# A change to a kernel

A Trainium2 kernel in raw Bass. Each change is traced through the code before it is run; then its result is given, and at the end why.

## The inputs

From the reference program:

~~~python
kernel_name = 'mk_adj_resnorm_d2_adj_r2_8d173a'
~~~

The reference program's inputs, by name, type and shape:

~~~text
x: float32 [64, 128, 256]
adj: int32 [128, 128]
L0_gnn_W_heads: float32 [4, 256, 256]
L0_gnn_a_heads: float32 [4, 512]
L0_gnn_W_out: float32 [1024, 256]
L0_gnn_a_out: float32 [512]
L0_gnn_w1: float32 [256, 256]
L0_gnn_b1: float32 [256]
L0_gnn_w2: float32 [256, 256]
L0_gnn_b2: float32 [256]
L0_gnn_ln_gamma: float32 [256]
L0_gnn_ln_beta: float32 [256]
L1_gnn_Wq: float32 [256, 256]
L1_gnn_bq: float32 [256]
L1_gnn_Wk: float32 [256, 256]
L1_gnn_bk: float32 [256]
L1_gnn_Wv: float32 [256, 256]
L1_gnn_bv: float32 [256]
L1_gnn_Wo: float32 [256, 256]
L1_gnn_bo: float32 [256]
~~~

## The kernel

This version passes the check below. Parts that the changes do not touch are left out, as marked.

~~~python
from contextlib import ExitStack
import concourse.bass as bass
from concourse import mybir
F32 = mybir.dt.float32
F32R = mybir.dt.float32r
BF16 = mybir.dt.bfloat16
I32 = mybir.dt.int32
ALU = mybir.AluOpType
ACT = mybir.ActivationFunctionType
AX = mybir.AxisListType.X
P = 128
F = 256
KC = F // P
G = 2
HA = 4
O1 = HA * F
K1 = O1 // P
HM = 8
DH = F // HM
RT = P // DH
OB = HM // RT
MASKED = -1e11
SLOPE = 0.01
EPS = 1e-5
LAGS = {"X": 0, "A": 1, "B": 2, "D": 3, "C": 4, "E": 5}
LOW = 32
PRODUCTS = [
# ... lines 28 to 39 left out
PLACE = {product: place for product, place, _, _ in PRODUCTS}
class Count:
    def __init__(self, base, step=0, turn=None):
        self.base, self.step, self.turn = base, step, turn
    def first(self, n):
        return self.turn is None and self.base == n
    def plus(self, n):
        return Count(self.base + n, self.step, self.turn)
    def times(self, n):
        return Count(self.base * n, self.step * n, self.turn)
    def half(self):
        return Count(self.base // 2, self.step // 2, self.turn)
    def value(self):
        return self.base if self.turn is None else self.turn * self.step + self.base
def build(nc, x, xT, adj, W_heads, W_headsT, a_heads, W_out, W_outT, a_out, w1, b1, w2, b2, ln_gamma, ln_beta,
          WqT, bq, WkT, bk, WvT, bv, WoT, bo, eye, pick, pick2, out):
    NB = x.shape[0]
    NG = NB // G
    FULL = LAGS["E"] + 3
    TURNS = (NG - FULL) // 2
# ... lines 60 to 62 left out
    with ExitStack() as ctx:
        def sb(name, shape, dt=F32):
            return ctx.enter_context(nc.sbuf_tensor(name, shape, dt))
        def parts(name, shape):
            return [sb(name + "_high", shape, F32R), sb(name + "_low", shape, F32R)]
        wh_w = parts("wh_w", [P, KC, O1])
        wf_w = parts("wf_w", [P, KC, P])
        wo_w = parts("wo_w", [P, K1, F + 2])
# ... lines 71 to 76 left out
        ident = sb("ident", [P, P])
        ident_r = sb("ident_r", [P, P], F32R)
        ident_b = sb("ident_b", [P, P], BF16)
        mask4 = sb("mask4", [P, 4, P], BF16)
        pick_r = sb("pick_r", [LOW + 2 * HA, 2 * HA, P], F32R)
        pick2_f = sb("pick2_f", [4, 2, P])
        pick2_r = sb("pick2_r", [4, 2, P], F32R)
        ones_r = sb("ones_r", [P, P], F32R)
        colsum = sb("colsum", [P, F + 2])
# ... lines 86 to 90 left out
        b1_c = sb("b1_c", [P, KC])
# ... lines 92 to 95 left out
        x_in = sb("x_in", [P, 2, KC * G * P])
        x_t = parts("x_t", [P, KC, G, P])
# ... lines 98 to 104 left out
        gat_e = sb("gat_e", [P, G, O1])
# ... lines 106 to 110 left out
        add2_p = sb("add2_p", [P, G, P])
# ... lines 112 to 139 left out
        qk_p = sb("qk_p", [P, RT, OB, G, P])
        qk_max = sb("qk_max", [P, RT, OB * G])
        qk_pt = sb("qk_pt", [P, RT, OB, G, P])
# ... lines 143 to 149 left out
        out_s = sb("out_s", [P, 2, G, F])
        stage_w = wh[:].rearrange("p b n -> p (b n)")
        stage_wo = shared[:].rearrange("p (k n) -> p k n", k=K1)
        stage_s = qk_p[:].rearrange("p a b c d -> p (a b c d)")
        stage_s2 = qk_pt[:].rearrange("p a b c d -> p (a b c d)")
        stage_wt = gat_g[:].rearrange("p b n -> p (b n)").rearrange("p (h oc c) -> p h oc c", h=HA, oc=KC)
        stage_wot = gat_e[:].rearrange("p b n -> p (b n)").rearrange("p (oc k) -> p oc k", oc=KC)
        ones = y[:, 0, 0:P]
        pick_f = add_p[0:LOW + 2 * HA].rearrange("p h b m -> p (h b) m")
        adj_s = sb("adj_s", [P, P], I32)
        a_cols = sb("a_cols", [P, HA, KC, 2])
        ao_cols = sb("ao_cols", [P, KC, 2])
        stage_f = sb("stage_f", [P, KC, P])
        small_w = [(w1, w1_w), (w2, w2_w), (WqT, wq_w), (WkT, wk_w), (WvT, wv_w), (WoT, wp_w)]
        small_all = 16 * (len(small_w) + 8)
        def small_stage(i):
            s = stage_s if i < 4 else stage_s2
            i %= 4
            return s[:, i * KC * F:(i + 1) * KC * F].rearrange("p (k n) -> p k n", k=KC)
        bank = {"d0": ctx.enter_context(nc.psum_tensor("d0", [P, 1024], F32)),
                "d1": ctx.enter_context(nc.psum_tensor("d1", [P, 1024], F32))}
        for name in ("b4", "b5", "b6", "b7"):
            bank[name] = ctx.enter_context(nc.psum_tensor(name, [P, 512], F32))
        def at(product):
            return bank[PLACE[product]]
        by_name = {}
        def sems(names):
            new = {n: ctx.enter_context(nc.semaphore(n)) for n in names.split()}
            by_name.update(new)
            return new
        pe_done = sems("ffn1_done f_t_done qk_scores_done_0 qk_scores_done_1 ffn2_done add_scores_done_0 "
                    "add_scores_done_1 wh2_done_0 wh2_done_1 wh_done_0 wh_done_1 f2_t_done add2_scores_done "
                    "p2_t_done qk_probs_t_done_0 qk_probs_t_done_1 p_t_done_0 p_t_done_1 x1_t_done gat2_done "
                    "mha_done_0 mha_done_1 gat_done_0 gat_done_1 q_done k_done mha_t_done v_done proj_done")
        act_done = sems("x_t_high hid_ready f_t_high qk_exp_0 qk_exp_1 add_exp wh_ready_0 wh_ready_1 add2_exp "
                     "p2_t_ready qk_pt_ready_0 qk_pt_ready_1 p_t_ready_0 p_t_ready_1 x1_t_high gat2_exp gat2_high "
                     "slope_0 slope_1 slope2 gat_exp_0 gat_exp_1 q_ready k_ready mha_t_high")
        dve_done = sems("x_t_low hid_high hid_low f_t_low qk_max_0 qk_max_1 qk_sub_0 qk_sub_1 y_ready y_stats y_mv "
                     "leaky_0 leaky_1 add_max_ready add_sub y_scaled y_added y1_stats y1_mv wh2_ready_0 wh2_ready_1 "
                     "f2_high f2_low add_sum_ready add_rec_ready add_norm x1_ready f2_t_ready leaky2 "
                     "add2_max_ready add2_sub add2_sum_ready add2_rec_ready add2_norm x1_t_low gat2_ready "
                     "gat2_low mha_rec_0 mha_rec_1 mha_ready_0 mha_ready_1 gat_ready_0 gat_ready_1 gat_high_0 "
                     "gat_high_1 mha_t_low v_ready y2_ready y2_stats y2_mv out_ready")
        pool_done = sems("xb_ready vare_ready rstd_ready vare1_ready rstd1_ready vare2_ready rstd2_ready x1b_ready "
                      "gat_low_0 gat_low_1")
        x_landed = [ctx.enter_context(nc.semaphore(f"x_landed_{i}")) for i in range(2)]
        xres_landed = [ctx.enter_context(nc.semaphore(f"xres_landed_{i}")) for i in range(2)]
        stored = [ctx.enter_context(nc.semaphore(f"stored_{i}")) for i in range(2)]
        prepared = sems("heads_t_landed heads_landed masks_landed out_landed small_landed pool_constants head_scores "
                        "head_scores_copied wf_high wf_parts idents_ready mask_ready wh_high wh_low out_scores "
                        "out_scores_copied wo_high wo_parts ones_ready sums_done b1_ready small_high small_low")
        def flat(t, names):
            return t.rearrange(f"p {names} -> p ({names})")
        block = ctx.enter_context(nc.Block())
        def iterations(eng, body):
            def one(it):
                g = {s: it.plus(-lag) for s, lag in LAGS.items()}
                live = {s for s, c in g.items() if it.turn is not None or 0 <= c.base < NG}
                body(g, live, it)
            for i in range(FULL):
                one(Count(i))
            with eng.Fori(0, TURNS) as turn:
                for u in range(2):
                    one(Count(FULL + u, 2, turn))
            for i in range(NG, NG + LAGS["E"]):
                one(Count(i))
        @block.sync
        def _(sp):
            sp.dma_start(stage_wt, W_headsT).then_inc(prepared["heads_t_landed"], 16)
            for kc in range(KC):
                sp.dma_start(stage_w.rearrange("p (k h o) -> p k h o", k=KC, h=HA)[:, kc],
                             W_heads.rearrange("h (k p) o -> k p h o", k=KC)[kc]).then_inc(prepared["heads_landed"], 16)
            def body(g, live, it):
                if it.first(1):
                    sp.dma_start(stage_wot, W_outT).then_inc(prepared["out_landed"], 16)
                    sp.dma_start(stage_wo[:, :, 0:F], W_out.rearrange("(k p) n -> p k n", p=P))\
                        .then_inc(prepared["out_landed"], 16)
                if it.first(2):
                    for i, (w, _) in enumerate(small_w):
                        sp.dma_start(small_stage(i), w.rearrange("(k p) n -> p k n", p=P))\
                            .then_inc(prepared["small_landed"], 16)
                    for dst, src in ((gamma_r, ln_gamma), (beta_r, ln_beta), (b2_r, b2), (bv_r, bv), (bo_r, bo)):
                        sp.dma_start(dst[:], src.rearrange("(a o) -> a o", a=1).broadcast_to([P, F]))\
                            .then_inc(prepared["small_landed"], 16)
                    for dst, src in ((b1_c, b1), (bq_c, bq), (bk_c, bk)):
                        sp.dma_start(dst[:], src).then_inc(prepared["small_landed"], 16)
                if "X" in live:
                    par = g["X"].base % 2
                    if g["X"].base >= 2:
                        sp.wait_ge(dve_done["x_t_low"], g["X"].plus(-1).value())
                    sp.dma_start(x_in[:, par], xT[:, g["X"].value()]).then_inc(x_landed[par], 16)
                if "B" in live:
                    par = g["B"].base % 2
                    if g["B"].base >= 2:
                        sp.wait_ge(pool_done["xb_ready"], g["B"].plus(-1).value())
                    sp.dma_start(x_res[:, par], x_groups[:, g["B"].value()]).then_inc(xres_landed[par], 16)
                if "E" in live:
                    par = g["E"].base % 2
                    sp.wait_ge(dve_done["out_ready"], g["E"].plus(1).value())
                    sp.dma_start(out_groups[:, g["E"].value()], out_s[:, par]).then_inc(stored[par], 16)
            iterations(sp, body)
            for par in range(2):
                sp.wait_ge(stored[par], 16 * (NG // 2))
        @block.tensor
        def _(pe):
            def read(product, it):
                ring = [p for p in PRODUCTS if p[1] == PLACE[product]]
                here = [p[0] for p in ring].index(product)
                for back in range(1, 8 * len(ring)):
                    _, _, stage, last_read = ring[(here - back) % len(ring)]
                    before = it.plus((here - back) // len(ring) - LAGS[stage])
                    if it.turn is not None or 0 <= before.base < NG:
                        return by_name[last_read], before.plus(1).value()
                return prepared["wf_parts"], 1
# ... lines 264 to 271 left out
            def split_product(dst, lhs, rhs):
                n = len(lhs[0])
                for k in range(n):
                    for i, (a, b) in enumerate(((0, 0), (0, 1), (1, 0))):
                        mm = pe.matmul(dst, lhs[a][k], rhs[b][k], start=(k == 0 and i == 0),
                                       stop=(k == n - 1 and i == 2))
                return mm
            def chunks(pair, index):
                return [[index(t, k) for k in range(KC)] for t in pair]
            def body(g, live, it):
                X, A, B, D, C = [stage in live for stage in "XABDC"]
                n_x, n_a, n_b, n_d, n_c = [g[stage].plus(1).value() for stage in "XABDC"]
                if it.first(1):
                    pe.wait_ge(prepared["idents_ready"], 5)
                    pe.wait_ge(prepared["mask_ready"], 1)
                if it.first(2):
                    pe.wait_ge(prepared["wo_parts"], 1)
                    pe.wait_ge(prepared["out_scores_copied"], 1)
                    for part in wo_w:
                        for k in range(K1):
                            mm = pe.matmul(bank["b5"][:, 0:F + 2], ones_r[:], part[:, k, :], start=(k == 0 and part is wo_w[0]),
                                           stop=(k == K1 - 1 and part is wo_w[1]))
                    mm.then_inc(prepared["sums_done"], 1)
                    pe.wait_ge(prepared["small_landed"], small_all)
                    pe.wait_ge(act_done["p_t_ready_0"], 1)
                    for fc in range(KC):
                        for oc in range(KC):
                            mm = pe.matmul(bank["b4"][:, fc:fc + 1], small_stage(0)[:, oc, fc * P:(fc + 1) * P],
                                           ones[:, 0:1], start=(oc == 0), stop=(oc == KC - 1))
                    mm.then_inc(prepared["sums_done"], 1)
                    pe.wait_ge(prepared["b1_ready"], 1)
                if it.first(3):
                    pe.wait_ge(prepared["small_low"], len(small_w))
                    pe.wait_ge(prepared["pool_constants"], 5)
                if A:
                    pe.wait_ge(dve_done["f_t_low"], n_a)
# ... lines 308 to 349 left out
                def wh2_product(b):
                    pe.wait_ge(*read(f"wh2_{b}", it))
                    ps = at(f"wh2_{b}")
                    pe.wait_ge(dve_done[f"gat_high_{b}"], n_b)
                    pe.wait_ge(pool_done[f"gat_low_{b}"], n_b)
                    mm = split_product(ps[:, 0:F + 2], [[t[:, b, k, :] for k in range(K1)] for t in gat_gp],
                                       [[t[:, k, :] for k in range(K1)] for t in wo_w])
                    mm.then_inc(pe_done[f"wh2_done_{b}"], 1)
# ... lines 358 to 374 left out
                def wh_product(b):
                    pe.wait_ge(*read(f"wh_{b}", it))
                    ps = at(f"wh_{b}")
                    for half in range(2):
                        cols = slice(half * 512, (half + 1) * 512)
                        mm = split_product(ps[:, cols], chunks(x_t, lambda t, k: t[:, k, b, :]),
                                           chunks(wh_w, lambda t, k: t[:, k, cols]))
                    mm.then_inc(pe_done[f"wh_done_{b}"], 1)
                if it.first(1):
                    pe.wait_ge(prepared["wh_low"], 1)
                if A:
                    wh_product(0)
                if A:
                    wh_product(1)
                if it.first(1):
                    pe.wait_ge(prepared["out_landed"], 16 * 3)
                    pe.wait_ge(dve_done["leaky_0"], 1)
                    for k in range(K1):
                        for oc in range(KC):
                            mm = pe.matmul(bank["b5"][:, 2 * k:2 * k + 2], stage_wot[:, oc, k * P:(k + 1) * P],
                                           ao_cols[:, oc], start=(oc == 0), stop=(oc == KC - 1))
                    mm.then_inc(prepared["out_scores"], 1)
                if A:
                    pe.wait_ge(dve_done["add_norm"], n_a)
                    for hp in range(HA // 2):
# ... lines 400 to 406 left out
                if C:
                    for half in range(2):
                        pe.wait_ge(*read(f"qk_probs_t_{half}", it))
                        ps = at(f"qk_probs_t_{half}")
                        pe.wait_ge(act_done[f"qk_exp_{half}"], n_c)
                        for r in range(2):
                            for j in range(OB * G):
                                c = (r * OB * G + j) * P
                                mm = pe.transpose(ps[:, c:c + P], qk_p[:, 2 * half + r, j // G, j % G, :], ident[:])
                        mm.then_inc(pe_done[f"qk_probs_t_done_{half}"], 1)
                if B:
                    pe.wait_ge(*read("f2_t", it))
# ... lines 419 to 432 left out
                def gat_product(b):
                    pe.wait_ge(act_done["wh_ready_1"], n_a)
                    pe.wait_ge(act_done["p_t_ready_1"], n_a)
                    pe.wait_ge(*read(f"gat_{b}", it))
                    ps = at(f"gat_{b}")
                    for k in range(K1):
                        mm = pe.matmul(ps[:, k * P:(k + 1) * P], wh[:, b, k * P:(k + 1) * P],
                                       add_pt[:, k // KC, b, :], start=True, stop=True)
                    mm.then_inc(pe_done[f"gat_done_{b}"], 1)
                if A:
                    gat_product(0)
                if B:
                    pe.wait_ge(*read("add2_scores", it))
                    ps = at("add2_scores")
                    pe.wait_ge(dve_done["f2_t_ready"], n_b)
# ... lines 448 to 454 left out
                def mha_product(b):
                    pe.wait_ge(act_done["qk_pt_ready_1"], n_c)
                    pe.wait_ge(dve_done["v_ready"], n_c)
                    pe.wait_ge(*read(f"mha_{b}", it))
                    ps = at(f"mha_{b}")
                    for h in range(HM):
                        mm = pe.matmul(ps[:, h * (DH + 1):(h + 1) * (DH + 1)], qk_pt[:, h % RT, h // RT, b, :],
                                       v_s[:, b, h, :], start=True, stop=True)
                    mm.then_inc(pe_done[f"mha_done_{b}"], 1)
                if C:
                    mha_product(0)
                def qk_product(name, w):
                    pe.wait_ge(act_done["x1_t_high"], n_d)
                    pe.wait_ge(dve_done["x1_t_low"], n_d)
                    pe.wait_ge(*read(name, it))
                    ps = at(name)
                    for ob in range(OB):
                        mm = split_product(ps[:, ob * F:(ob + 1) * F],
                                           chunks(w, lambda t, k: t[:, k, ob * P:(ob + 1) * P]),
                                           chunks(x1_t, lambda t, k: t[:, k].rearrange("p b n -> p (b n)")))
                    mm.then_inc(pe_done[f"{name}_done"], 1)
# ... lines 476 to 534 left out
        @block.scalar
        def _(act):
            act.dma_start(a_cols[:], a_heads).then_inc(prepared["heads_t_landed"], 16)
            act.dma_start(ident[:], eye).then_inc(prepared["masks_landed"], 16)
            act.dma_start(pick_f, pick).then_inc(prepared["masks_landed"], 16)
            act.dma_start(pick2_f[:], pick2).then_inc(prepared["masks_landed"], 16)
            act.dma_start(adj_s[:], adj).then_inc(prepared["masks_landed"], 16)
            act.dma_start(ao_cols[:], a_out).then_inc(prepared["out_landed"], 16)
            act.wait_ge(prepared["masks_landed"], 16 * 4)
            act.activation(ident_r[:], ident[:], ACT.Copy).then_inc(prepared["idents_ready"], 1)
            act.activation(ident_b[:], ident[:], ACT.Copy).then_inc(prepared["idents_ready"], 1)
            act.activation(pick_r[:], pick_f, ACT.Copy).then_inc(prepared["idents_ready"], 1)
            act.activation(pick2_r[:], pick2_f[:], ACT.Copy).then_inc(prepared["idents_ready"], 1)
            act.wait_ge(prepared["pool_constants"], 5)
            act.activation(ones_r[:], ones, ACT.Copy).then_inc(prepared["idents_ready"], 1)
            act.wait_ge(prepared["heads_landed"], 16 * KC)
            act.activation(flat(wh_w[0][:], "k n"), stage_w, ACT.Copy).then_inc(prepared["wh_high"], 1)
            def body(g, live, it):
                X, A, B, D, C = [stage in live for stage in "XABDC"]
                n_x, n_a, n_b, n_d, n_c = [g[stage].plus(1).value() for stage in "XABDC"]
                if it.first(3):
                    act.wait_ge(prepared["b1_ready"], 1)
                if A:
                    for hp in range(HA // 2):
# ... lines 559 to 571 left out
                if C:
                    for half in range(2):
                        act.wait_ge(dve_done[f"qk_sub_{half}"], n_c)
                        t = qk_p[:, 2 * half:2 * half + 2].rearrange("p r o b m -> p (r o b m)")
                        act.activation(t, t, ACT.Exp, scale=float(DH) ** -0.5).then_inc(act_done[f"qk_exp_{half}"], 1)
                def wh_copy(b):
                    act.wait_ge(pe_done[f"wh_done_{b}"], n_a)
                    a = act.activation(wh[:, b, :], at(f"wh_{b}")[:], ACT.Copy, bias=1.0)
                    a.then_inc(act_done[f"wh_ready_{b}"], 1)
                if it.first(1):
                    act.wait_ge(prepared["wh_low"], 1)
                if A:
                    wh_copy(0)
                    wh_copy(1)
                if A:
                    for hp in range(2):
                        act.wait_ge(pe_done[f"p_t_done_{hp}"], n_a)
                        act.activation(add_pt[:, 2 * hp:2 * hp + 2].rearrange("p h b m -> p (h b m)"),
                                       at(f"p_t_{hp}")[:], ACT.Copy)\
                            .then_inc(act_done[f"p_t_ready_{hp}"], 1)
                if it.first(1):
                    act.wait_ge(prepared["out_scores_copied"], 1)
                    act.activation(wo_w[0][:], stage_wo, ACT.Copy).then_inc(prepared["wo_high"], 1)
                if C:
                    for half in range(2):
                        act.wait_ge(pe_done[f"qk_probs_t_done_{half}"], n_c)
                        act.activation(qk_pt[:, 2 * half:2 * half + 2].rearrange("p r o b m -> p (r o b m)"),
                                       at(f"qk_probs_t_{half}")[:], ACT.Copy)\
                            .then_inc(act_done[f"qk_pt_ready_{half}"], 1)
                if D:
                    act.wait_ge(pe_done["x1_t_done"], n_d)
                    act.activation(x1_t[0][:].rearrange("p k b n -> p (k b n)"), at("x1_t")[:], ACT.Copy)\
                        .then_inc(act_done["x1_t_high"], 1)
                if B:
                    act.wait_ge(pe_done["add2_scores_done"], n_b)
                    act.activation(flat(add2_p[:], "b m"), at("add2_scores")[:, 0:G * P], ACT.Copy, scale=SLOPE)\
                        .then_inc(act_done["slope2"], 1)
                if A:
                    act.wait_ge(pe_done["gat_done_0"], n_a)
                    act.activation(gat_e[:, 0, :], at("gat_0")[:], ACT.Exp, bias=-1.0).then_inc(act_done["gat_exp_0"], 1)
                if B:
                    act.wait_ge(dve_done["add2_sub"], n_b)
                    t = add2_p[:].rearrange("p b m -> p (b m)")
                    act.activation(t, t, ACT.Exp).then_inc(act_done["add2_exp"], 1)
                if X:
                    par = g["X"].base % 2
                    act.wait_ge(x_landed[par], g["X"].half().plus(1).times(16).value())
                    act.activation(x_t[0][:].rearrange("p k b n -> p (k b n)"), x_in[:, par], ACT.Copy)\
                        .then_inc(act_done["x_t_high"], 1)
                def add_bias(name, dst, bias):
                    act.wait_ge(pe_done[f"{name}_done"], n_d)
                    for ob in range(OB):
                        a = act.activation(dst[:, ob].rearrange("p b n -> p (b n)"), at(name)[:, ob * F:(ob + 1) * F],
                                           ACT.Identity, bias=bias[:, ob:ob + 1])
                    a.then_inc(act_done[f"{name}_ready"], 1)
                if D:
                    add_bias("q", q_s, bq_c)
                if X:
                    act.wait_ge(pe_done["f_t_done"], n_x)
                    act.activation(f_t[:].rearrange("p b n -> p (b n)"), at("f_t")[0:LOW + 2 * HA, 0:G * P], ACT.Copy)\
                        .then_inc(act_done["f_t_high"], 1)
                if A:
                    act.wait_ge(pe_done["gat_done_1"], n_a)
                    act.activation(gat_e[:, 1, :], at("gat_1")[:], ACT.Exp, bias=-1.0).then_inc(act_done["gat_exp_1"], 1)
                if it.first(2):
                    act.wait_ge(prepared["small_landed"], small_all)
                    for i, (_, pair) in enumerate(small_w):
                        act.activation(pair[0][:], small_stage(i), ACT.Copy).then_inc(prepared["small_high"], 1)
                if D:
                    add_bias("k", k_s, bk_c)
                if C:
# ... lines 643 to 653 left out
                if B:
                    act.wait_ge(dve_done["gat2_ready"], n_b)
                    act.activation(gat2_gp[0][:], gat2_g, ACT.Copy).then_inc(act_done["gat2_high"], 1)
            iterations(act, body)
        @block.gpsimd
        def _(pool):
            pool.memset(stage_f[:], 0.0).then_inc(prepared["pool_constants"], 1)
            pool.memset(ones, 1.0).then_inc(prepared["pool_constants"], 1)
            pool.memset(power[:], -0.5).then_inc(prepared["pool_constants"], 1)
            pool.memset(eps[:], EPS).then_inc(prepared["pool_constants"], 1)
            pool.memset(v_s[:], 1.0).then_inc(prepared["pool_constants"], 1)
            pool.wait_ge(prepared["wh_high"], 1)
            pool.tensor_tensor(flat(wh_w[1][:], "k n"), stage_w, flat(wh_w[0][:], "k n").bitcast(F32), ALU.subtract)\
                .then_inc(prepared["wh_low"], 1)
            pool.wait_ge(prepared["pool_constants"], 5)
            def inverse_deviation(var, vare, var_ready, vare_ready, rstd, rstd_ready, n):
                pool.wait_ge(var_ready, n)
                pool.tensor_tensor(vare[:], var, eps[:], ALU.add).then_inc(vare_ready, 1)
                pool.wait_ge(vare_ready, n)
                pool.tensor_tensor(rstd[:], vare[:], power[:], ALU.pow).then_inc(rstd_ready, 1)
            def body(g, live, it):
                A, D, C, E = ("A" in live), ("D" in live), ("C" in live), ("E" in live)
                n_a, n_d, n_c, n_e = [g[stage].plus(1).value() for stage in "ADCE"]
                if E:
                    inverse_deviation(mv2[:, g["E"].base % 2, :, 1], vare2, dve_done["y2_mv"], pool_done["vare2_ready"],
                                      rstd2, pool_done["rstd2_ready"], n_e)
                if D:
                    par = g["D"].base % 2
                    pool.wait_ge(xres_landed[par], g["D"].half().plus(1).times(16).value())
                    for b in range(G):
                        p = pool.tensor_tensor(xb[:, b], x_res[:, par, b], beta_r[:], ALU.add)
                    p.then_inc(pool_done["xb_ready"], 1)
                    inverse_deviation(mv[:, :, 1], vare, dve_done["y_mv"], pool_done["vare_ready"], rstd, pool_done["rstd_ready"], n_d)
                    inverse_deviation(mv1[:, :, 1], vare1, dve_done["y1_mv"], pool_done["vare1_ready"], rstd1,
                                      pool_done["rstd1_ready"], n_d)
                    pool.wait_ge(dve_done["x1_ready"], n_d)
                    for b in range(G):
                        p = pool.tensor_tensor(x1b[:, par, b], x1[:, b], bo_r[:], ALU.add)
                    p.then_inc(pool_done["x1b_ready"], 1)
                if A:
                    for b in range(G):
                        pool.wait_ge(dve_done[f"gat_high_{b}"], n_a)
                        pool.tensor_tensor(gat_gp[1][:, b].rearrange("p k n -> p (k n)"), gat_g[:, b, :],
                                           gat_gp[0][:, b].rearrange("p k n -> p (k n)").bitcast(F32), ALU.subtract)\
                            .then_inc(pool_done[f"gat_low_{b}"], 1)
                if it.first(2):
                    for i, (_, pair) in enumerate(small_w):
                        pool.wait_ge(prepared["small_high"], i + 1)
                        pool.tensor_tensor(pair[1][:], small_stage(i), pair[0][:].bitcast(F32), ALU.subtract)\
                            .then_inc(prepared["small_low"], 1)
            iterations(pool, body)
        @block.vector
        def _(dve):
            dve.wait_ge(prepared["pool_constants"], 5)
            dve.wait_ge(prepared["head_scores"], 1)
            scores = bank["b7"][:, 0:KC * HA * 2].rearrange("p (k h t) -> p k h t", k=KC, h=HA)
# ... lines 710 to 715 left out
            dve.tensor_tensor(wf_w[1][:], stage_f[:], wf_w[0][:].bitcast(F32), ALU.subtract)\
                .then_inc(prepared["wf_parts"], 1)
            dve.wait_ge(prepared["masks_landed"], 16 * 4)
            dve.tensor_scalar(mask4[:], adj_s[:].unsqueeze(1).broadcast_to([P, 4, P]), 0, MASKED, ALU.is_le, ALU.mult)\
                .then_inc(prepared["mask_ready"], 1)
            def row_stats(src, stats, ready):
                for b in range(G):
                    d = dve.bn_stats(stats[:, b], src[:, b])
                d.then_inc(ready, 1)
            def mean_variance(mv, stats, ready):
                for b in range(G):
                    d = dve.bn_aggr(mv[:, b], stats[:, b])
                d.then_inc(ready, 1)
            def body(g, live, it):
                X, A, B, D, C, E = [stage in live for stage in "XABDCE"]
                n_x, n_a, n_b, n_d, n_c, n_e = [g[stage].plus(1).value() for stage in "XABDCE"]
                if it.first(1):
                    dve.wait_ge(prepared["idents_ready"], 3)
                if it.first(2):
                    dve.wait_ge(prepared["sums_done"], 1)
                    dve.tensor_scalar(colsum[:, 0:F], bank["b5"][:, 0:F], -1.0, None, ALU.add)
                    dve.tensor_copy(colsum[:, F:F + 2], bank["b5"][:, F:F + 2])
                    dve.wait_ge(prepared["sums_done"], 2)
                    dve.tensor_scalar(b2_r[:], b2_r[:], -1.0, None, ALU.add)
                    dve.tensor_tensor(b1_c[:], b1_c[:], bank["b4"][:, 0:KC], ALU.subtract).then_inc(prepared["b1_ready"], 1)
                    dve.wait_ge(prepared["b1_ready"], 1)
                if E:
                    dve.wait_ge(dve_done["y2_stats"], n_e)
# ... lines 744 to 760 left out
                if E:
                    par = g["E"].base % 2
                    dve.wait_ge(pool_done["rstd2_ready"], n_e)
                    if g["E"].base >= 2:
                        dve.wait_ge(stored[par], g["E"].half().times(16).value())
                    for b in range(G):
                        d = dve.tensor_scalar(out_s[:, par, b], y2[:, par, b], mv2[:, par, b, 0:1], rstd2[:, b:b + 1],
                                              ALU.subtract, ALU.mult)
                    d.then_inc(dve_done["out_ready"], 1)
                if D:
# ... lines 771 to 773 left out
                    dve.tensor_tensor(flat(hid_p[1][:], "k b n"), flat(hid[:], "k b n"),
                                      flat(hid_p[0][:], "k b n").bitcast(F32), ALU.subtract).then_inc(dve_done["hid_low"], 1)
                def qk_less_max(half):
                    dve.wait_ge(pe_done[f"qk_scores_done_{half}"], n_c)
                    s3 = at(f"qk_scores_{half}")[:].rearrange("p (j m) -> p j m", m=P)
                    mx = flat(qk_max[:, 2 * half:2 * half + 2], "r j")
                    dve.tensor_reduce(mx, s3, AX, ALU.max).then_inc(dve_done[f"qk_max_{half}"], 1)
                    dve.wait_ge(dve_done[f"qk_max_{half}"], n_c)
                    dve.tensor_tensor(qk_p[:, 2 * half:2 * half + 2].rearrange("p r o b m -> p (r o b) m"), s3,
                                      mx.unsqueeze(2).broadcast_to([P, 2 * OB * G, P]), ALU.subtract)\
                        .then_inc(dve_done[f"qk_sub_{half}"], 1)
                if C:
                    qk_less_max(0)
                if A:
                    dve.wait_ge(act_done["add_exp"], n_a)
                    p3 = add_p[:].rearrange("p h b m -> p (h b) m")
                    dve.tensor_reduce(add_sum[:], p3, AX, ALU.add).then_inc(dve_done["add_sum_ready"], 1)
                if D:
                    dve.wait_ge(pe_done["ffn2_done"], n_d)
                    dve.tensor_tensor(y[:], at("ffn2")[:].rearrange("p (b n) -> p b n", b=G),
                                      b2_r[:].unsqueeze(1).broadcast_to([P, G, F]), ALU.add).then_inc(dve_done["y_ready"], 1)
                    dve.wait_ge(dve_done["y_ready"], n_d)
                    row_stats(y, stats, dve_done["y_stats"])
# ... lines 797 to 805 left out
                    dve.wait_ge(dve_done["add_rec_ready"], n_a)
                    dve.tensor_tensor(p3, p3, add_rec[:].unsqueeze(2).broadcast_to([P, HA * G, P]), ALU.mult)\
                        .then_inc(dve_done["add_norm"], 1)
                if it.first(1):
                    dve.wait_ge(prepared["out_scores"], 1)
                    dve.tensor_copy(stage_wo[:, :, F:F + 2], bank["b5"][:, 0:2 * K1].rearrange("p (k t) -> p k t", k=K1))\
                        .then_inc(prepared["out_scores_copied"], 1)
                    dve.wait_ge(prepared["wo_high"], 1)
                    dve.tensor_tensor(wo_w[1][:], stage_wo, wo_w[0][:].bitcast(F32), ALU.subtract)\
                        .then_inc(prepared["wo_parts"], 1)
                if D:
                    dve.wait_ge(pool_done["rstd_ready"], n_d)
                    for b in range(G):
# ... lines 819 to 829 left out
                def wh2_values(b):
                    dve.wait_ge(pe_done[f"wh2_done_{b}"], n_b)
                    dve.tensor_tensor(wh2[:, b], at(f"wh2_{b}")[:, 0:F + 2], colsum[:], ALU.subtract)\
                        .then_inc(dve_done[f"wh2_ready_{b}"], 1)
# ... lines 834 to 850 left out
                if B:
                    dve.wait_ge(pe_done["f2_t_done"], n_b)
                    dve.tensor_copy(flat(f2_t[:], "b n"), at("f2_t")[0:4, 0:G * P]).then_inc(dve_done["f2_t_ready"], 1)
                if D:
                    dve.wait_ge(act_done["x1_t_high"], n_d)
                    dve.tensor_tensor(flat(x1_t[1][:], "k b n"), at("x1_t")[:], flat(x1_t[0][:], "k b n").bitcast(F32),
                                      ALU.subtract).then_inc(dve_done["x1_t_low"], 1)
                if B:
                    dve.wait_ge(act_done["slope2"], n_b)
                    p2 = flat(add2_p[:], "b m")
                    dve.tensor_tensor(p2, at("add2_scores")[:, 0:G * P], p2, ALU.max).then_inc(dve_done["leaky2"], 1)
# ... lines 862 to 864 left out
                    dve.tensor_tensor(add2_p[:], add2_p[:], add2_max[:].unsqueeze(2).broadcast_to([P, G, P]),
                                      ALU.subtract).then_inc(dve_done["add2_sub"], 1)
                def gat(b):
                    dve.wait_ge(act_done[f"gat_exp_{b}"], n_a)
                    dve.scalar_tensor_tensor(out=gat_g[:, b], in0=gat_e[:, b], scalar=1.0, in1=at(f"gat_{b}")[:],
                                             op0=ALU.min, op1=ALU.max).then_inc(dve_done[f"gat_ready_{b}"], 1)
                    dve.wait_ge(dve_done[f"gat_ready_{b}"], n_a)
                    dve.tensor_copy(flat(gat_gp[0][:, b], "k n"), gat_g[:, b])\
                        .then_inc(dve_done[f"gat_high_{b}"], 1)
                if A:
                    gat(0)
                if X:
                    dve.wait_ge(act_done["x_t_high"], n_x)
                    dve.tensor_tensor(flat(x_t[1][:], "k b n"), x_in[:, g["X"].base % 2], flat(x_t[0][:], "k b n").bitcast(F32),
                                      ALU.subtract).then_inc(dve_done["x_t_low"], 1)
                if B:
                    dve.wait_ge(act_done["add2_exp"], n_b)
                    dve.tensor_reduce(add2_sum[:], add2_p[:], AX, ALU.add).then_inc(dve_done["add2_sum_ready"], 1)
                    dve.wait_ge(dve_done["add2_sum_ready"], n_b)
                    dve.reciprocal(add2_rec[:], add2_sum[:]).then_inc(dve_done["add2_rec_ready"], 1)
# ... lines 885 to 896 left out
                if X:
                    dve.wait_ge(act_done["f_t_high"], n_x)
                    low = flat(f_t[LOW:LOW + 2 * HA], "b n")
                    dve.tensor_tensor(low, at("f_t")[LOW:LOW + 2 * HA, 0:G * P], low.bitcast(F32), ALU.subtract)\
# ... lines 901 to 903 left out
                if C:
                    dve.wait_ge(act_done["mha_t_high"], n_c)
                    dve.tensor_tensor(flat(mha_t[1][:], "k b n"), at("mha_t")[:], flat(mha_t[0][:], "k b n").bitcast(F32),
                                      ALU.subtract).then_inc(dve_done["mha_t_low"], 1)
                if D:
                    dve.wait_ge(pe_done["v_done"], n_d)
                    dve.tensor_tensor(v_s[:, :, :, 0:DH], at("v")[:].rearrange("p (b h d) -> p b h d", b=G, h=HM),
                                      bv_r[:].rearrange("p (h d) -> p h d", h=HM).unsqueeze(1)
                                      .broadcast_to([P, G, HM, DH]), ALU.add).then_inc(dve_done["v_ready"], 1)
                if B:
                    dve.wait_ge(act_done["gat2_exp"], n_b)
# ... lines 915 to 929 left out
def kernel(x, adj, L0_gnn_W_heads, L0_gnn_a_heads, L0_gnn_W_out, L0_gnn_a_out, L0_gnn_w1, L0_gnn_b1, L0_gnn_w2,
# ... lines 931 to 941 left out
    def columns(v):
        return np.asarray(v).reshape(-1, P).T
    x_t = np.asarray(x).reshape(-1, G, P, KC, P).transpose(4, 0, 3, 1, 2).reshape(P, -1, KC * G * P)
# ... lines 945 to 957 left out
    for name, a in arrays.items():
        a = np.ascontiguousarray(a)
        feeds[f"in_{name}"] = a
        args[name] = nc.dram_tensor(f"in_{name}", a.shape, mybir.dt.from_np(a.dtype), kind="ExternalInput").ap()
    out = nc.dram_tensor("out_x", tuple(np.shape(x)), F32, kind="ExternalOutput").ap()
# ... lines 963 to 965 left out
~~~

## The check

Each version is built for the chip and then run in the instruction-level simulator with its race detector on. The run must end, and the outputs must be finite and agree with the reference within bounds. A version can fail by a data race, a semaphore race, a deadlock, NaN or inf, wrong values, a read of memory that it has not written, or a refusal by the build. The simulator fills memory that was never written with NaN and refuses most reads of bytes that still belong to an earlier tile. The race detector takes semaphore waits and drains, with what follows from them, as order. Queue order serves between TensorE's matmuls and transposes, except in the row-tile case below; on another engine it does not order a compute instruction's write after an earlier compute instruction's read, whatever the distance. It also counts as data races, when nothing orders them, two engines on one PSUM bank and 32-partition quadrant, reads included; two matmuls from different row tiles of one tiling mode into one bank and quadrant; and two Pool instructions in which different Q7 cores both read or both write the same 16 partitions, the cores being counted from each operand's start partition. A wait on an engine's compute instruction covers its earlier compute instructions. Most reads of SBUF or PSUM bytes last written under another tensor's name are refused, padding included.

## Change 1, to the kernel above

~~~diff
--- before.py
+++ after.py
@@ -286,20 +286,18 @@
                     pe.wait_ge(prepared["mask_ready"], 1)
                 if it.first(2):
                     pe.wait_ge(prepared["wo_parts"], 1)
-                    pe.wait_ge(prepared["out_scores_copied"], 1)
+                    pe.wait_ge(dve_done["gat_ready_0"], 1)
                     for part in wo_w:
                         for k in range(K1):
-                            mm = pe.matmul(bank["b5"][:, 0:F + 2], ones_r[:], part[:, k, :], start=(k == 0 and part is wo_w[0]),
+                            mm = pe.matmul(bank["d0"][:, 0:F + 2], ones_r[:], part[:, k, :], start=(k == 0 and part is wo_w[0]),
                                            stop=(k == K1 - 1 and part is wo_w[1]))
                     mm.then_inc(prepared["sums_done"], 1)
                     pe.wait_ge(prepared["small_landed"], small_all)
-                    pe.wait_ge(act_done["p_t_ready_0"], 1)
                     for fc in range(KC):
                         for oc in range(KC):
-                            mm = pe.matmul(bank["b4"][:, fc:fc + 1], small_stage(0)[:, oc, fc * P:(fc + 1) * P],
+                            mm = pe.matmul(bank["d0"][:, 512 + fc:513 + fc], small_stage(0)[:, oc, fc * P:(fc + 1) * P],
                                            ones[:, 0:1], start=(oc == 0), stop=(oc == KC - 1))
                     mm.then_inc(prepared["sums_done"], 1)
-                    pe.wait_ge(prepared["b1_ready"], 1)
                 if it.first(3):
                     pe.wait_ge(prepared["small_low"], len(small_w))
                     pe.wait_ge(prepared["pool_constants"], 5)
@@ -382,18 +380,12 @@
                     mm.then_inc(pe_done[f"wh_done_{b}"], 1)
                 if it.first(1):
                     pe.wait_ge(prepared["wh_low"], 1)
+                if it.first(2):
+                    pe.wait_ge(prepared["b1_ready"], 1)
                 if A:
                     wh_product(0)
                 if A:
                     wh_product(1)
-                if it.first(1):
-                    pe.wait_ge(prepared["out_landed"], 16 * 3)
-                    pe.wait_ge(dve_done["leaky_0"], 1)
-                    for k in range(K1):
-                        for oc in range(KC):
-                            mm = pe.matmul(bank["b5"][:, 2 * k:2 * k + 2], stage_wot[:, oc, k * P:(k + 1) * P],
-                                           ao_cols[:, oc], start=(oc == 0), stop=(oc == KC - 1))
-                    mm.then_inc(prepared["out_scores"], 1)
                 if A:
                     pe.wait_ge(dve_done["add_norm"], n_a)
                     for hp in range(HA // 2):
@@ -441,6 +433,14 @@
                     mm.then_inc(pe_done[f"gat_done_{b}"], 1)
                 if A:
                     gat_product(0)
+                if it.first(1):
+                    pe.wait_ge(prepared["out_landed"], 16 * 3)
+                    pe.wait_ge(dve_done["leaky_0"], 1)
+                    for k in range(K1):
+                        for oc in range(KC):
+                            mm = pe.matmul(bank["b5"][:, 2 * k:2 * k + 2], stage_wot[:, oc, k * P:(k + 1) * P],
+                                           ao_cols[:, oc], start=(oc == 0), stop=(oc == KC - 1))
+                    mm.then_inc(prepared["out_scores"], 1)
                 if B:
                     pe.wait_ge(*read("add2_scores", it))
                     ps = at("add2_scores")
@@ -535,20 +535,11 @@
         @block.scalar
         def _(act):
             act.dma_start(a_cols[:], a_heads).then_inc(prepared["heads_t_landed"], 16)
+            act.dma_start(adj_s[:], adj).then_inc(prepared["masks_landed"], 16)
             act.dma_start(ident[:], eye).then_inc(prepared["masks_landed"], 16)
             act.dma_start(pick_f, pick).then_inc(prepared["masks_landed"], 16)
             act.dma_start(pick2_f[:], pick2).then_inc(prepared["masks_landed"], 16)
-            act.dma_start(adj_s[:], adj).then_inc(prepared["masks_landed"], 16)
             act.dma_start(ao_cols[:], a_out).then_inc(prepared["out_landed"], 16)
-            act.wait_ge(prepared["masks_landed"], 16 * 4)
-            act.activation(ident_r[:], ident[:], ACT.Copy).then_inc(prepared["idents_ready"], 1)
-            act.activation(ident_b[:], ident[:], ACT.Copy).then_inc(prepared["idents_ready"], 1)
-            act.activation(pick_r[:], pick_f, ACT.Copy).then_inc(prepared["idents_ready"], 1)
-            act.activation(pick2_r[:], pick2_f[:], ACT.Copy).then_inc(prepared["idents_ready"], 1)
-            act.wait_ge(prepared["pool_constants"], 5)
-            act.activation(ones_r[:], ones, ACT.Copy).then_inc(prepared["idents_ready"], 1)
-            act.wait_ge(prepared["heads_landed"], 16 * KC)
-            act.activation(flat(wh_w[0][:], "k n"), stage_w, ACT.Copy).then_inc(prepared["wh_high"], 1)
             def body(g, live, it):
                 X, A, B, D, C = [stage in live for stage in "XABDC"]
                 n_x, n_a, n_b, n_d, n_c = [g[stage].plus(1).value() for stage in "XABDC"]
@@ -580,6 +571,10 @@
                     a.then_inc(act_done[f"wh_ready_{b}"], 1)
                 if it.first(1):
                     act.wait_ge(prepared["wh_low"], 1)
+                if it.first(2):
+                    act.wait_ge(prepared["small_landed"], small_all)
+                    for i, (_, pair) in enumerate(small_w):
+                        act.activation(pair[0][:], small_stage(i), ACT.Copy).then_inc(prepared["small_high"], 1)
                 if A:
                     wh_copy(0)
                     wh_copy(1)
@@ -589,9 +584,6 @@
                         act.activation(add_pt[:, 2 * hp:2 * hp + 2].rearrange("p h b m -> p (h b m)"),
                                        at(f"p_t_{hp}")[:], ACT.Copy)\
                             .then_inc(act_done[f"p_t_ready_{hp}"], 1)
-                if it.first(1):
-                    act.wait_ge(prepared["out_scores_copied"], 1)
-                    act.activation(wo_w[0][:], stage_wo, ACT.Copy).then_inc(prepared["wo_high"], 1)
                 if C:
                     for half in range(2):
                         act.wait_ge(pe_done[f"qk_probs_t_done_{half}"], n_c)
@@ -602,22 +594,35 @@
                     act.wait_ge(pe_done["x1_t_done"], n_d)
                     act.activation(x1_t[0][:].rearrange("p k b n -> p (k b n)"), at("x1_t")[:], ACT.Copy)\
                         .then_inc(act_done["x1_t_high"], 1)
-                if B:
-                    act.wait_ge(pe_done["add2_scores_done"], n_b)
-                    act.activation(flat(add2_p[:], "b m"), at("add2_scores")[:, 0:G * P], ACT.Copy, scale=SLOPE)\
-                        .then_inc(act_done["slope2"], 1)
-                if A:
-                    act.wait_ge(pe_done["gat_done_0"], n_a)
-                    act.activation(gat_e[:, 0, :], at("gat_0")[:], ACT.Exp, bias=-1.0).then_inc(act_done["gat_exp_0"], 1)
-                if B:
-                    act.wait_ge(dve_done["add2_sub"], n_b)
-                    t = add2_p[:].rearrange("p b m -> p (b m)")
-                    act.activation(t, t, ACT.Exp).then_inc(act_done["add2_exp"], 1)
                 if X:
                     par = g["X"].base % 2
                     act.wait_ge(x_landed[par], g["X"].half().plus(1).times(16).value())
                     act.activation(x_t[0][:].rearrange("p k b n -> p (k b n)"), x_in[:, par], ACT.Copy)\
                         .then_inc(act_done["x_t_high"], 1)
+                if it.first(0):
+                    act.wait_ge(prepared["masks_landed"], 16 * 4)
+                    act.activation(ident_r[:], ident[:], ACT.Copy).then_inc(prepared["idents_ready"], 1)
+                    act.activation(ident_b[:], ident[:], ACT.Copy).then_inc(prepared["idents_ready"], 1)
+                    act.activation(pick_r[:], pick_f, ACT.Copy).then_inc(prepared["idents_ready"], 1)
+                    act.activation(pick2_r[:], pick2_f[:], ACT.Copy).then_inc(prepared["idents_ready"], 1)
+                    act.wait_ge(prepared["pool_constants"], 5)
+                    act.activation(ones_r[:], ones, ACT.Copy).then_inc(prepared["idents_ready"], 1)
+                    act.wait_ge(prepared["heads_landed"], 16 * KC)
+                    act.activation(flat(wh_w[0][:], "k n"), stage_w, ACT.Copy).then_inc(prepared["wh_high"], 1)
+                if B:
+                    act.wait_ge(pe_done["add2_scores_done"], n_b)
+                    act.activation(flat(add2_p[:], "b m"), at("add2_scores")[:, 0:G * P], ACT.Copy, scale=SLOPE)\
+                        .then_inc(act_done["slope2"], 1)
+                if A:
+                    act.wait_ge(pe_done["gat_done_0"], n_a)
+                    act.activation(gat_e[:, 0, :], at("gat_0")[:], ACT.Exp, bias=-1.0).then_inc(act_done["gat_exp_0"], 1)
+                if it.first(1):
+                    act.wait_ge(prepared["out_scores_copied"], 1)
+                    act.activation(wo_w[0][:], stage_wo, ACT.Copy).then_inc(prepared["wo_high"], 1)
+                if B:
+                    act.wait_ge(dve_done["add2_sub"], n_b)
+                    t = add2_p[:].rearrange("p b m -> p (b m)")
+                    act.activation(t, t, ACT.Exp).then_inc(act_done["add2_exp"], 1)
                 def add_bias(name, dst, bias):
                     act.wait_ge(pe_done[f"{name}_done"], n_d)
                     for ob in range(OB):
@@ -633,10 +638,6 @@
                 if A:
                     act.wait_ge(pe_done["gat_done_1"], n_a)
                     act.activation(gat_e[:, 1, :], at("gat_1")[:], ACT.Exp, bias=-1.0).then_inc(act_done["gat_exp_1"], 1)
-                if it.first(2):
-                    act.wait_ge(prepared["small_landed"], small_all)
-                    for i, (_, pair) in enumerate(small_w):
-                        act.activation(pair[0][:], small_stage(i), ACT.Copy).then_inc(prepared["small_high"], 1)
                 if D:
                     add_bias("k", k_s, bk_c)
                 if C:
@@ -733,11 +734,11 @@
                     dve.wait_ge(prepared["idents_ready"], 3)
                 if it.first(2):
                     dve.wait_ge(prepared["sums_done"], 1)
-                    dve.tensor_scalar(colsum[:, 0:F], bank["b5"][:, 0:F], -1.0, None, ALU.add)
-                    dve.tensor_copy(colsum[:, F:F + 2], bank["b5"][:, F:F + 2])
+                    dve.tensor_scalar(colsum[:, 0:F], bank["d0"][:, 0:F], -1.0, None, ALU.add)
+                    dve.tensor_copy(colsum[:, F:F + 2], bank["d0"][:, F:F + 2])
                     dve.wait_ge(prepared["sums_done"], 2)
                     dve.tensor_scalar(b2_r[:], b2_r[:], -1.0, None, ALU.add)
-                    dve.tensor_tensor(b1_c[:], b1_c[:], bank["b4"][:, 0:KC], ALU.subtract).then_inc(prepared["b1_ready"], 1)
+                    dve.tensor_tensor(b1_c[:], b1_c[:], bank["d0"][:, 512:512 + KC], ALU.subtract).then_inc(prepared["b1_ready"], 1)
                     dve.wait_ge(prepared["b1_ready"], 1)
                 if E:
                     dve.wait_ge(dve_done["y2_stats"], n_e)
@@ -806,13 +807,6 @@
                     dve.wait_ge(dve_done["add_rec_ready"], n_a)
                     dve.tensor_tensor(p3, p3, add_rec[:].unsqueeze(2).broadcast_to([P, HA * G, P]), ALU.mult)\
                         .then_inc(dve_done["add_norm"], 1)
-                if it.first(1):
-                    dve.wait_ge(prepared["out_scores"], 1)
-                    dve.tensor_copy(stage_wo[:, :, F:F + 2], bank["b5"][:, 0:2 * K1].rearrange("p (k t) -> p k t", k=K1))\
-                        .then_inc(prepared["out_scores_copied"], 1)
-                    dve.wait_ge(prepared["wo_high"], 1)
-                    dve.tensor_tensor(wo_w[1][:], stage_wo, wo_w[0][:].bitcast(F32), ALU.subtract)\
-                        .then_inc(prepared["wo_parts"], 1)
                 if D:
                     dve.wait_ge(pool_done["rstd_ready"], n_d)
                     for b in range(G):
@@ -855,6 +849,10 @@
                     dve.wait_ge(act_done["x1_t_high"], n_d)
                     dve.tensor_tensor(flat(x1_t[1][:], "k b n"), at("x1_t")[:], flat(x1_t[0][:], "k b n").bitcast(F32),
                                       ALU.subtract).then_inc(dve_done["x1_t_low"], 1)
+                if X:
+                    dve.wait_ge(act_done["x_t_high"], n_x)
+                    dve.tensor_tensor(flat(x_t[1][:], "k b n"), x_in[:, g["X"].base % 2], flat(x_t[0][:], "k b n").bitcast(F32),
+                                      ALU.subtract).then_inc(dve_done["x_t_low"], 1)
                 if B:
                     dve.wait_ge(act_done["slope2"], n_b)
                     p2 = flat(add2_p[:], "b m")
@@ -873,10 +871,13 @@
                         .then_inc(dve_done[f"gat_high_{b}"], 1)
                 if A:
                     gat(0)
-                if X:
-                    dve.wait_ge(act_done["x_t_high"], n_x)
-                    dve.tensor_tensor(flat(x_t[1][:], "k b n"), x_in[:, g["X"].base % 2], flat(x_t[0][:], "k b n").bitcast(F32),
-                                      ALU.subtract).then_inc(dve_done["x_t_low"], 1)
+                if it.first(1):
+                    dve.wait_ge(prepared["out_scores"], 1)
+                    dve.tensor_copy(stage_wo[:, :, F:F + 2], bank["b5"][:, 0:2 * K1].rearrange("p (k t) -> p k t", k=K1))\
+                        .then_inc(prepared["out_scores_copied"], 1)
+                    dve.wait_ge(prepared["wo_high"], 1)
+                    dve.tensor_tensor(wo_w[1][:], stage_wo, wo_w[0][:].bitcast(F32), ALU.subtract)\
+                        .then_inc(prepared["wo_parts"], 1)
                 if B:
                     dve.wait_ge(act_done["add2_exp"], n_b)
                     dve.tensor_reduce(add2_sum[:], add2_p[:], AX, ALU.add).then_inc(dve_done["add2_sum_ready"], 1)
~~~

### Trace

1. The hunks, in order:
   - PE, trip 2: the column sums go to `bank["d0"]` cols 0:258 and 512:514 in place of b5 and b4. The wait `gat_ready_0` replaces `out_scores_copied`, and the `p_t_ready_0` wait goes.
   - PE: the `b1_ready` wait moves to just before `wh_product(0)`.
   - PE, trip 1: the `out_scores` matmuls (b5, `stage_wot`, `ao_cols`) move from after `wh_product(1)` to after `gat_product(0)`.
   - ACT preamble: `adj_s` is loaded first among the masks. The ident, ones and `wh_high` copies move into trip 0, after `x_t_high`.
   - ACT: the small-weight copies move up to before `wh_copy`. `wo_high` moves to after `gat_exp_0`. The X block moves up to before `slope2`.
   - DVE: sums are read from d0. The `out_scores_copied`/`wo_parts` block moves to after `gat(0)`. The `x_t_low` block moves up to before `slope2`.

2. The sums in d0. `d0` is [P, 1024] F32, 4 KiB per partition, hence two banks. The first sum takes bytes 0 to 1031 (first bank), the second bytes 2048 to 2055 (second bank). DVE reads cols 0:258 after `sums_done` 1 while PE may write col 512 on, which is another bank, so the two do not meet. Both groups start with a start flag in their own bank. For fc=0 and fc=1 in the second bank the groups run one after the other (fc outer), so a flag clear by fc=1 does not touch the finished data of fc=0.

3. Is d0 free at trip 2? The table PRODUCTS is left out. `gat_0` needs 1024 columns and so sits in d0 or d1; the new wait on `gat_ready_0` fits d0, and it covers ACT's `gat_exp_0` too, since DVE waits on that first. Full placement cannot be settled. The next d0 writer among wide products at trip 2 is a wh product, behind `b1_ready` 1, which DVE raises after its three reads. The DVE reads come before the `b1_ready` increment on the same engine, and a wait on a compute instruction covers earlier compute instructions.

4. Could the moved `b1_ready` wait deadlock? DVE at trip 2 blocks on `sums_done` 1 and 2; PE issues both before it reaches the wait, needing `wo_parts`, `gat_ready_0` and `small_landed`. The first two come from DVE trip 1, the last from SP with no wait in front. No cycle.

5. ACT trip 0. `x_t_high` needs `x_landed[0]` 16, issued by SP with no wait at g=0. Then `masks_landed` 64, `pool_constants` 5 and `heads_landed` 32 all come from preambles. Pool's `wh_low` waits for `wh_high`, now in trip 0, and nothing in trip 0 before it on ACT needs Pool's later work. PE's `idents_ready` 5 stands at trip 1. DVE's `idents_ready` 3 at trip 1 still covers `pick_r`, the third increment, so `pick_f` (the bytes of `add_p`) has been read by then. This holds.

6. X moved earlier. Does `x_t_high` overwrite `x_t` while PE still reads it? ACT has by then waited `wh_done_0` and `wh_done_1` for the A group of the same trip, and `x_t_low` follows `x_t_high` by semaphore. At trip 0 there is no A. SP's reuse of `x_in` waits `x_t_low` g-1 as before. Ordered.

7. Small weights on ACT at trip 2 now precede `wh_copy`. They need `small_landed`, which comes from SP alone: 16 × (6 + 8) = 224, and SP issues 6 + 5 + 3 = 14 transfers. `small_high` feeds Pool, which waits by i+1. PE's sum reads `small_stage(0)` too, but these two readers, on SBUF, do not conflict. Nothing blocks here.

8. `out_scores` at trip 1 on PE. The waits that travel with it are `out_landed` 48 (two SP loads and `ao_cols`, 3 × 16) and `leaky_0` 1. In b5, nothing of a live A product that is printed to follow is narrow: only `gat_1`, 1024 wide, comes later. `add_scores` of trip 2 comes behind `wo_parts`, which follows the DVE read of b5. The bank raises no objection on the printed lines.

9. The SBUF operand of those matmuls. `stage_wot = gat_e[:]...rearrange("p (oc k) -> p oc k", oc=KC)`. `gat_e` is [128, 2, 1024], so `stage_wot[:, 0, 0:1024]` is exactly `gat_e[:, 0, :]` and `stage_wot[:, 1]` is `gat_e[:, 1, :]`. The matmuls for k=0..7 and oc=0,1 read all of both. Who writes `gat_e` next? ACT at trip 1: `act.wait_ge(pe_done["gat_done_0"], n_a)` with n_a = 1, then `act.activation(gat_e[:, 0, :], at("gat_0")[:], ACT.Exp, bias=-1.0)`.

10. Does `gat_done_0` 1 cover the reads? It is attached to the last matmul of `gat_product(0)`. Before the change the `out_scores` matmuls stood ahead of `gat_product(0)` on PE, so that completion covered them. Now they stand behind it: PE finishes `gat_0`, raises `gat_done_0` to 1, and only then issues 16 matmuls reading `gat_e`. ACT needs nothing else to start the Exp.

11. Is there another order? ACT's `out_scores_copied` wait, which would follow the matmuls through DVE, is now after `gat_exp_0`. ACT's earlier waits at trip 1 (`wh_done`, `p_t_done`, `wh_low`, `x_landed`) all concern events ahead of `gat_0` or independent of PE. PE, for its part, waits on `out_landed` and `leaky_0`, not on `gat_exp_0`; an order that way round would in any case feed Exp values in as W_out. The Trainium skill says engines run in parallel and meet only through semaphores. So PE's read of `gat_e[:, 0, :]` and ACT's write of it are unordered.

12. The second half. `gat_exp_1` writes `gat_e[:, 1, :]` after `gat_done_1`, whose matmuls come later on PE than `out_scores`, as `gat_1` follows; ACT also has `out_scores_copied` behind it by then. That half is safe.

13. Other remaining moves. `wo_high` after `gat_exp_0` and `wo_parts` after `gat(0)` form a chain PE → DVE → ACT → DVE without a cycle: DVE's `gat(0)` needs `gat_exp_0`, which ACT issues before its `out_scores_copied` wait.

14. Weighing: the unordered pair on `gat_e[:, 0, :]` exists in every run, since no semaphore joins it, and the detector is expected to report it at trip 1. Overwritten W_out rows could also give wrong attention scores, but the race is met first. The forecast is a data race.

Verdict before the run: it fails with a data race (chance of passing: 3 in 100).

### Result

The version failed with a data race.

~~~text
RaceCondition: Single-core race (core 0)
WRITE(gat_e) without proper synchronization with prior op READ(gat_e) which is PE instruction #73, but this WRITE is only synchronized with PE instructions through #72.
Prior Instruction I-270 :  PE Matmult wait:S[leaky_0]>=1 out=[dt.float32@b5_set:[[512, 128], [1, 2]]] in=[dt.float32@ao_cols_set:[[4, 128], [1, 2]], dt.float32@gat_e_set:[[2048, 128], [1, 128]]] start_tensor_calc=True stop_tensor_calc=False tile_size=(128, 128) tile_position=(0, 0) 
Current Instruction I-3584 : ACT Activation wait:S[gat_done_0]>=1 out=[dt.float32@gat_e_set:[[2048, 128], [1, 1024]]] in=[dt.float32@d0_set:[[1024, 128], [1, 1024]], -1, 1, 0] func=ActivationFunctionType.Exp  update:S[gat_exp_0]++1
~~~

## Trying a fix

Steps 9 to 11 found this: ACT's I-3584 is `gat_exp_0`, synchronized through PE #72 by `gat_done_0`, while #73 (I-270) reads `gat_e` as `stage_wot`. ACT must wait for `out_scores`, which keeps the matmuls behind `gat_product(0)`.

~~~diff
--- before.py
+++ after.py
@@ -616,4 +616,6 @@
                 if A:
                     act.wait_ge(pe_done["gat_done_0"], n_a)
+                    if it.first(1):
+                        act.wait_ge(prepared["out_scores"], 1)
                     act.activation(gat_e[:, 0, :], at("gat_0")[:], ACT.Exp, bias=-1.0).then_inc(act_done["gat_exp_0"], 1)
                 if it.first(1):
~~~

`out_scores` is raised by the last of the 16 matmuls, so both halves of `gat_e` have been read before either Exp. PE needs only `out_landed` and `leaky_0` there, neither behind `gat_exp_0`; DVE's `gat(0)` then proceeds, so no cycle shows. The residual risk is a hidden conflict in left-out placements: a b5 product likely absent before DVE's copy, an early d0 writer at trip 2, or another use of `shared`. Chance of passing: 85 in 100.

The patched version passed the check.

The pass bears out the cause: `out_scores`, raised after the last of the 16 matmuls, closes the fault in the simulator; no run was on a chip. The wait cures it by ordering the reads before `gat_exp_0`. It gives up the overlap of that Exp with the moved matmuls at trip 1. The forecast's risks rested on left-out placements; the pass shows no conflict there, but no hunk was tested alone.

## Why change 1 failed

The deciding rule is coverage: a wait on an engine's compute instruction covers that instruction and its earlier compute instructions, not later ones. It comes from the check's terms. Before the change, the `out_scores` matmuls stood ahead of `gat_product(0)`, so ACT's wait on `gat_done_0` covered them. A chip could be harmed: the Trainium skill says engines run in parallel and unsynchronised access is a real hazard, so W_outT could be overwritten by Exp values before it is read.

The trace in hindsight. Steps 9 to 11 decided it: the `gat_e` alias, what `gat_done_0` covers, and the missing second order.

One false detail in step 10: "only then issues 16 matmuls". The Trainium skill says the sequencer pops the next instruction without waiting for a matmul to drain, so they may be issued before `gat_done_0` rises; what matters is that the increment does not cover them.

Steps 3 and 8 rested partly on left-out lines: the PRODUCTS table and which products use d0 and b5. Step 12's order of `gat_1` does too, but its `out_scores_copied` wait is printed. The message settles that `gat_0` sits in d0. The patched version keeps the d0 sums and the moved waits and passes, which settles the doubts of steps 3 and 8 for the simulator. Step 11's list of ACT's earlier waits passes over left-out lines 559 to 571; the message settles that point, since it finds the write ordered only through PE #72.

To carry over. When reads move behind the instruction whose semaphore releases the next writer of their bytes, resolve any alias and check whether that writer's wait, or another chain of waits, still covers the moved reads.
